# Slot-table construction in the token phase: shared tile one-hots on the Vector engine, weight rows moved from GpSimd to the Scalar engine

A Trainium2 kernel in raw Bass, reviewed for correctness before it was run.

## The reference

~~~python
import numpy as np
import jax
import jax.numpy as jnp
def _softmax(x, axis=-1):
    return jax.nn.softmax(x, axis=axis)
def _gelu(x):
    return jax.nn.gelu(x, approximate=True)
def _silu(x):
    return jax.nn.silu(x)
def _sigmoid(x):
    return jax.nn.sigmoid(x)
def _layernorm(x, axis=-1, eps=1e-05):
    m = jnp.mean(x, axis=axis, keepdims=True)
    v = jnp.var(x, axis=axis, keepdims=True)
    return (x - m) / jnp.sqrt(v + eps)
def _scatter_add(tgt, idx, src, axis=0):
    return tgt.at[idx].add(src)
def _segment_sum(src, seg, n):
    return jax.ops.segment_sum(src, seg, n)
kernel_name = 'mk_gnn_ffn_d1_gnn_r8_1b2186'
def setup_inputs(seed: int=0):
    np.random.seed(seed)
    _w = jnp.asarray
    def _rec_inputs():
        import jax
        import jax.numpy as jnp
        _gk = jax.random.key(seed)
        x = -0.0002117 + 1 * jax.random.normal(jax.random.fold_in(_gk, 1), (6250, 256), jnp.float32)
        src = jax.random.randint(jax.random.fold_in(_gk, 2), (100000,), 0, 6250, jnp.int32)
        dst = jax.random.randint(jax.random.fold_in(_gk, 3), (100000,), 0, 6250, jnp.int32)
        _o = jnp.argsort(dst, stable=True)
        src = src[_o]
        dst = dst[_o]
        return (x, src, dst)
    x, src, dst = _rec_inputs()
    def _L0_gnn_setup():
        import jax, jax.numpy as jnp
        import numpy as np
        NEG = -1000.0
        SLOPE = 0.01
        N_NODES, N_EDGES, D_IN, D_OUT, N_HEADS = (12500, 200000, 256, 64, 4)
        key = jax.random.key(seed)
        k0, k1, k2, k3, k4 = jax.random.split(key, 5)
        h = jax.random.normal(k0, (N_NODES, D_IN), jnp.float32)
        src = jax.random.randint(k1, (N_EDGES,), 0, N_NODES)
        dst = jax.random.randint(k2, (N_EDGES,), 0, N_NODES)
        W = jax.random.normal(k3, (N_HEADS, D_IN, D_OUT), jnp.float32) / np.sqrt(D_IN)
        att = jax.random.normal(k4, (N_HEADS, 2 * D_OUT), jnp.float32) / np.sqrt(2.0 * D_OUT)
        return {'h': h, 'W': W, 'att': att, 'src': src, 'dst': dst}
    _L0_gnn_all = _L0_gnn_setup()
    _L0_gnn_in = {k: v for k, v in _L0_gnn_all.items() if k in ('W', 'att')}
    del _L0_gnn_all
    def _L0_ffn_setup():
        import jax, jax.numpy as jnp
        import numpy as np
        E = 8
        K = 2
        D = 256
        H = 512
        DOUT = 256
        EPS = 1e-05
        key = jax.random.key(seed)
        ks = jax.random.split(key, 9)
        s = 0.02
        return {'x': jax.random.normal(ks[0], (4, 1024, D), jnp.float32), 'gamma': 1.0 + 0.05 * jax.random.normal(ks[1], (D,), jnp.float32), 'beta': 0.05 * jax.random.normal(ks[2], (D,), jnp.float32), 'Wr': 0.01 * jax.random.normal(ks[3], (D, E), jnp.float32), 'br': jnp.zeros((E,), jnp.float32), 'W1': s * jax.random.normal(ks[4], (E, D, H), jnp.float32), 'b1': s * jax.random.normal(ks[5], (E, H), jnp.float32), 'W2': s * jax.random.normal(ks[6], (E, H, DOUT), jnp.float32), 'b2': s * jax.random.normal(ks[7], (E, DOUT), jnp.float32)}
    _L0_ffn_all = _L0_ffn_setup()
    _L0_ffn_in = {k: v for k, v in _L0_ffn_all.items() if k in ('gamma', 'beta', 'Wr', 'br', 'W1', 'b1', 'W2', 'b2')}
    del _L0_ffn_all
    return {'x': x, 'src': src, 'dst': dst, 'L0_gnn_W': _L0_gnn_in['W'], 'L0_gnn_att': _L0_gnn_in['att'], 'L0_ffn_gamma': _L0_ffn_in['gamma'], 'L0_ffn_beta': _L0_ffn_in['beta'], 'L0_ffn_Wr': _L0_ffn_in['Wr'], 'L0_ffn_br': _L0_ffn_in['br'], 'L0_ffn_W1': _L0_ffn_in['W1'], 'L0_ffn_b1': _L0_ffn_in['b1'], 'L0_ffn_W2': _L0_ffn_in['W2'], 'L0_ffn_b2': _L0_ffn_in['b2']}
def reference(x, src, dst, L0_gnn_W, L0_gnn_att, L0_ffn_gamma, L0_ffn_beta, L0_ffn_Wr, L0_ffn_br, L0_ffn_W1, L0_ffn_b1, L0_ffn_W2, L0_ffn_b2):
    import jax
    import jax.numpy as jnp
    def _L0_gnn_ref(h, W, att, src, dst):
        import jax, jax.numpy as jnp
        import numpy as np
        NEG = -1000.0
        SLOPE = 0.01
        N_NODES, N_EDGES, D_IN, D_OUT, N_HEADS = (12500, 200000, 256, 64, 4)
        N = h.shape[0]
        H, _, F = W.shape
        z = jnp.einsum('nd,hdf->nhf', h, W)
        a_src, a_dst = (att[:, :F], att[:, F:])
        es = jnp.einsum('nhf,hf->nh', z, a_src)
        ed = jnp.einsum('nhf,hf->nh', z, a_dst)
        e = jax.nn.leaky_relu(es[src] + ed[dst], SLOPE)
        e = jnp.where(e == 0.0, NEG, e)
        m = jax.ops.segment_max(e, dst, num_segments=N)
        m = jnp.where(jnp.isfinite(m), m, 0.0)
        ex = jnp.exp(e - m[dst])
        denom = jax.ops.segment_sum(ex, dst, num_segments=N)
        safe = jnp.where(denom[dst] > 0.0, denom[dst], 1.0)
        alpha = ex / safe
        out = jax.ops.segment_sum(alpha[:, :, None] * z[src], dst, num_segments=N)
        return out.reshape(N, H * F)
    def _L0_ffn_ref(x, gamma, beta, Wr, br, W1, b1, W2, b2):
        import jax, jax.numpy as jnp
        import numpy as np
        E = 8
        K = 2
        D = 256
        H = 512
        DOUT = 256
        EPS = 1e-05
        mu = jnp.mean(x, axis=-1, keepdims=True)
        var = jnp.mean(jnp.square(x - mu), axis=-1, keepdims=True)
        xn = (x - mu) * jax.lax.rsqrt(var + EPS) * gamma + beta
        logits = jnp.einsum('bsd,de->bse', xn, Wr) + br
        top_vals, top_idx = jax.lax.top_k(logits, K)
        w = jax.nn.softmax(top_vals, axis=-1)
        w_full = jnp.einsum('bsk,bske->bse', w, jax.nn.one_hot(top_idx, E, dtype=w.dtype))
        y = jnp.zeros(x.shape[:-1] + (DOUT,), x.dtype)
        for e in range(E):
            h = jax.nn.gelu(jnp.einsum('bsd,dh->bsh', xn, W1[e]) + b1[e], approximate=False)
            y_e = jnp.einsum('bsh,hd->bsd', h, W2[e]) + b2[e]
            y = y + y_e * w_full[..., e, None]
        return y
    x = x + _L0_gnn_ref(_layernorm(x, axis=-1), L0_gnn_W, L0_gnn_att, src, dst)
    x = x + _L0_ffn_ref(_layernorm(x, axis=-1)[None], L0_ffn_gamma, L0_ffn_beta, L0_ffn_Wr, L0_ffn_br, L0_ffn_W1, L0_ffn_b1, L0_ffn_W2, L0_ffn_b2)[0]
    return x
_drawn_inputs = setup_inputs
def setup_inputs(seed=0):
    import zlib
    import numpy as np
    out = dict(_drawn_inputs(seed))
    spreads = {'L0_ffn_br': (0.0, 0.1)}
    factors = {'L0_ffn_gamma': 6.339, 'L0_ffn_beta': 5.221, 'L0_ffn_b1': 8.0, 'L0_ffn_b2': 4.402}
    for name, (base, spread) in spreads.items():
        noise = np.random.default_rng([zlib.crc32(name.encode()), seed]).standard_normal(out[name].shape)
        drawn = base * np.exp(spread * noise) if base else spread * noise
        out[name] = jnp.asarray(drawn.astype(out[name].dtype))
    for name, factor in factors.items():
        out[name] = (out[name] * factor).astype(out[name].dtype)
    return out
~~~

## The kernel before

This version passed the check below.

Parts that the change does not touch are left out, as marked.

~~~python
from contextlib import ExitStack
import concourse.bass as bass
from concourse import mybir
P = 128
F32 = mybir.dt.float32
I32 = mybir.dt.int32
ALU = mybir.AluOpType
ACT = mybir.ActivationFunctionType
AX_X = mybir.AxisListType.X
DVE_ONLY = (mybir.EngineType.DVE,)
PE_ONLY = (mybir.EngineType.PE,)
WHY_IN_RANGE = "the table is clamped on the chip to the buffer's range"
N_NODES, N_EDGES = 6250, 100000
D = 256
HEADS, HD = 4, 64
HB = HD + 1
ROW = HEADS * HB + HEADS
E, TOPK, HID = 8, 2, 512
NT = -(-N_NODES // P) + 1
NP = NT * P
PAD_ROW = (NT - 1) * P
ET = -(-N_EDGES // P)
PAD_DST = 8191
SB = 32
NB = -(-(ET + NT - 2) // SB)
NB += NB % 2
STEPS = NB * SB
SJ = -(-(STEPS + 1) // P)
SP = SJ * P
ST_ = (TOPK * N_NODES + E * (P - 1)) // P
XB = 4
ST_ += -ST_ % XB
STX = ST_ + XB
SLOTS = ST_ * P
BIG = 1e30
EPS = 1e-5
SLOPE, NEG = 0.01, -1000.0
class Chain:
    def __init__(self, eng, sem, base=0):
        self.eng, self.sem, self.base, self.n = eng, sem, base, 0
    def __call__(self, ins):
        self.n += 1
        ins.then_inc(self.sem, 1)
        self.eng.wait_ge(self.sem, self.base + self.n)
class Mem:
    def __init__(self, nc, ctx):
        self.nc, self.ctx = nc, ctx
    def sb(self, name, shape, dt=F32):
        return self.ctx.enter_context(self.nc.sbuf_tensor(name, shape, dt))
    def ps(self, name, shape):
        return self.ctx.enter_context(self.nc.psum_tensor(name, shape, F32))
    def sem(self, name):
        return self.ctx.enter_context(self.nc.semaphore(name))
    def sems(self, name, n):
        return [self.sem(f"{name}{i}") for i in range(n)]
def constants_phase(nc, K):
    with ExitStack() as ctx:
        m = Mem(nc, ctx)
        made = m.sem("const_made")
        block = ctx.enter_context(nc.Block())
        @block.gpsimd
        def _(pool):
            link = Chain(pool, made)
            link(nc.gpsimd.memset(K["ident"][:], 0.0))
            link(nc.gpsimd.affine_select(out=K["ident"][:], in_=K["ident"][:], compare_op=ALU.not_equal, fill=1.0,
                                         base=0, pattern=[[-1, P]], channel_multiplier=1))
            link(nc.gpsimd.iota(K["iota_row"][:], pattern=[[1, P]], base=0, channel_multiplier=0,
                                allow_small_or_imprecise_dtypes=True))
            link(nc.gpsimd.iota(K["iota_col"][:], pattern=[[0, 1]], base=0, channel_multiplier=1,
                                allow_small_or_imprecise_dtypes=True))
            link(nc.gpsimd.memset(K["ones"][:], 1.0))
            link(nc.gpsimd.memset(K["eps"][:], EPS))
def step_table_phase(nc, K, dram, src, dst):
    CH = ET // 2
    with ExitStack() as ctx:
        m = Mem(nc, ctx)
        ends = m.sb("tile_ends", [1, 2, ET], I32)
        tiles = m.sb("tile_ends_node_tile", [1, 2, ET])
        row = m.sb("cum_and_shift", [1, 2, ET])
        cb = m.sb("cum_and_shift_all", [P, 2, ET])
        one_row = m.sb("one_row", [1, ET])
        junk = m.sb("junk", [P, ET])
        iota_e = m.sb("iota_e", [P, ET])
        s_col = m.sb("s_col", [P, SJ])
        e_col, d_col, n_col = m.sb("e_col", [P, SJ]), m.sb("d_col", [P, SJ]), m.sb("n_col", [P, SJ])
# ... lines 86 to 99 left out
        turned, copied, rep_in = m.sem("turned"), m.sem("turn_copied"), m.sem("flags_rep_in")
        ctx.enter_context(nc.allow_non_contiguous_dma(reason="one word for an edge tile or a step, once"))
        block = ctx.enter_context(nc.Block())
        e_dram, n_dram, flag_dram = dram["step_edge_tile"], dram["step_node_tile"], dram["flags"]
        @block.sync
        def _(sp):
# ... lines 106 to 112 left out
            for at in (0, SP + 1):
                sp.dma_start(e_dram[at:at + 1].rearrange("(a b) -> a b", b=1), last_tile[:]).then_inc(tbl_out, 16)
            sp.dma_start(n_dram[0:SP].rearrange("(j p) -> p j", p=P), n_int[:]).then_inc(tbl_out, 16)
            sp.wait_ge(tbl_out, 64)
# ... lines 117 to 131 left out
        def _(pool):
            nc.gpsimd.iota(iota_e[:], pattern=[[1, ET]], base=0, channel_multiplier=0,
                           allow_small_or_imprecise_dtypes=True).then_inc(pool_c, 1)
            nc.gpsimd.iota(s_col[:], pattern=[[P, SJ]], base=0, channel_multiplier=1,
                           allow_small_or_imprecise_dtypes=True).then_inc(pool_c, 1)
            nc.gpsimd.memset(last_tile[:], ET - 1).then_inc(pool_c, 1)
            pool.wait_ge(idx_in, 48)
            pool.wait_ge(e_done, 1)
# ... lines 140 to 163 left out
        def _(dve):
# ... lines 165 to 173 left out
            link(v.tensor_tensor(row[0:1, 1, :], row[0:1, 0, :], row[0:1, 1, :], ALU.subtract))
            v.tensor_tensor(row[0:1, 1, :], row[0:1, 1, :], tiles[0:1, 0, :], ALU.subtract).then_inc(row_done, 1)
            dve.wait_ge(bc_done, 1)
            for a in range(2):
# ... lines 178 to 206 left out
def chain_table_phase(nc, K):
    with ExitStack() as ctx:
# ... lines 209 to 214 left out
        def _(pe):
            pe.wait_ge(first_done, 1)
            nc.tensor.matmul(pf[:, 0:NB], K["ones"][0:1, :], first[:], start=True, stop=True).then_inc(f_bc, 1)
        @block.vector
        def _(dve):
# ... lines 220 to 228 left out
def mean_and_rstd(nc, dve, link, stats, mean, rstd, tmp, var_ready, std_ready, n):
# ... lines 230 to 238 left out
    link(v.tensor_tensor(tmp, tmp, half[:, :, 1, 2], ALU.add))
    v.tensor_scalar(rstd, tmp, 1.0 / D, None, ALU.mult).then_inc(var_ready, 1)
    dve.wait_ge(std_ready, n)
    link(v.reciprocal(rstd, rstd))
def node_phase(nc, K, dram, x, W, att):
    ZC = HEADS * HD
    CHUNKS = 5
    TC = NT // CHUNKS
    ZT = TC // 2
    with ExitStack() as ctx:
# ... lines 249 to 285 left out
        def _(pool):
            nc.gpsimd.memset(K["acc"][:], 0.0).then_inc(acc_zero, 1)
            pool.wait_ge(acc_zero, 1)
        @block.tensor
        def _(pe):
            pe.wait_ge(w_s, 16 * (HEADS + 1))
            pe.wait_ge(K["setup"], 1)
            nc.tensor.matmul(a_ps[:], K["ones"][0:1, :], att_in[:], start=True, stop=True).then_inc(att_bc, 1)
            pe.wait_ge(w_ready, 1)
            def turn(t, u):
# ... lines 296 to 316 left out
        def _(act):
            act.wait_ge(var_ready, 1)
            nc.scalar.activation(rstd[:], rstd[:], ACT.Sqrt, bias=K["eps"][:, 0:1]).then_inc(std_ready, 1)
            act.wait_ge(ln_ready, 1)
            def normalise(t, u):
# ... lines 322 to 337 left out
        def _(dve):
# ... lines 339 to 352 left out
            for c in range(CHUNKS):
                dve.wait_ge(x_in[c], 16)
                with dve.Fori(0, 2) as i:
                    for q in range(ZT):
                        t = i * ZT + (c * TC + q)
# ... lines 358 to 363 left out
            def take_rows(i):
                for u in range(2):
                    if not isinstance(i, int):
                        dve.wait_ge(z_out[u], i * 16)
                    for q in range(ZT):
# ... lines 369 to 374 left out
                        v.tensor_copy(K["ed"][:, bass.ds(t, 1), :].rearrange("p a h -> p (a h)"),
                                      z_ps[:, b, ZC + HEADS:ZC + 2 * HEADS]).then_inc(z_free, 1)
                    dve.wait_ge(zch, i * (2 * TC) + (2 * (u + 1) * ZT))
                    dve.sem_inc(z_copied, 1)
            take_rows(0)
            with dve.Fori(1, CHUNKS) as i:
                take_rows(i)
            dve.wait_ge(z_free, NT + 2)
def lasting(nc, ctx):
    m = Mem(nc, ctx)
    return {
        "ident": m.sb("ident", [P, P]), "iota_row": m.sb("iota_row", [P, P]), "iota_col": m.sb("iota_col", [P, 1]),
        "ones": m.sb("ones", [P, P]), "eps": m.sb("eps", [P, 1]), "setup": m.sem("setup"),
        "acc": m.sb("acc", [P, NT, HEADS * HB]),
    }
def graph_tables(nc, ctx):
    m = Mem(nc, ctx)
    return {
        "step_node": m.sb("step_node", [1, 1 + STEPS + SB], I32),
        "loc_dst": m.sb("loc_dst", [P, SP]),
        "src_idx": m.sb("src_idx", [P, SP], I32),
        "reset_fwd": m.sb("reset_fwd", [P, NB, P]),
        "reset_bwd": m.sb("reset_bwd", [P, NB, P]),
        "whole": m.sb("whole", [P, 2, NB]),
        "goes_on": m.sb("goes_on", [1, NB]), "first_node": m.sb("first_node", [P, NB]),
        "ed": m.sb("ed", [P, NT, HEADS]),
    }
def expert_buffers(nc, ctx):
    m = Mem(nc, ctx)
    return {
        "w1": m.sb("w1_all", [P, 2, E * HID]), "w2": m.sb("w2_all", [P, 4, E * D]),
        "b1": m.sb("b1_all", [P, E * HID]), "b2": m.sb("b2_all", [P, E * D]), "weights_in": m.sem("weights_in"),
        "tile_expert": m.sb("tile_expert", [1, STX], I32),
        "slot_token": m.sb("slot_token", [P, STX], I32), "slot_weight": m.sb("slot_weight", [P, STX]),
    }
def edge_phase(nc, K, dram):
    G4 = SB // 4
    S8 = SB // 8
    HK = HEADS * (SB + 1)
    YG = 4
    Y = 2 * YG
    GROUPS = SB // YG
    with ExitStack() as ctx:
# ... lines 418 to 451 left out
        BUILD = {0: (1, 3), 4: (2, 0), 6: (2, 1), 7: (2, 2)}
        SCORES, MAXIMA, CHAINS, ENTER, FIRST = 2, 3, 4, 5, 7
        TURN = {0: (1, "D2 D3 T4 T5"), 1: (1, "D4 T6 D5 T7"), 2: (1, "D6 D7"),
                5: (2, "T0 T1"), 6: (2, "D0 D1"), 7: (2, "T2 T3")}
        T_SCORES, T_ENDS, T_ENTER, T_WEIGHTS = 3, 4, 5, 6
# ... lines 457 to 460 left out
        def _(pool):
            Q = SB // 4
# ... lines 463 to 588 left out
        def _(dve):
            v = nc.vector
            PER = 14
            def reset(o, b):
                return K[("reset_fwd", "reset_bwd")[o]][:, bass.ds(b, 1), :].rearrange("p a i -> p (a i)")
            def build_onehots(b, u, g):
                loc = K["loc_dst"][:, bass.ds(b * SB + g * 8, 8)]
                v.tensor_tensor(onehot[:, u, g * 8:(g + 1) * 8, :],
                                loc.unsqueeze(2).broadcast_to([P, 8, P]),
                                K["iota_row"][:].unsqueeze(1).broadcast_to([P, 8, P]),
                                ALU.is_equal).then_inc(oh_built, 1)
            def scores(b, u, link, gathered):
                link(v.tensor_copy(whole_now[:], K["whole"][:, :, bass.ds(b, 1)].rearrange("p o b -> p (o b)")))
# ... lines 602 to 635 left out
            def exponents(b, link):
# ... lines 637 to 643 left out
                dve.wait_ge(g_done, b + 1)
                v.tensor_scalar(g4[:], g4[:], 1.0, None, ALU.subtract).then_inc(gm_ready, 1)
                link(v.tensor_tensor(top, fwd[:], bwd[:], ALU.max))
                v.tensor_tensor(top, e_ps[:, 0:P], top, ALU.subtract).then_inc(x_ready, 1)
            def first_scale(b, link):
                dve.wait_ge(gm_bc, b + 1)
                link(v.tensor_scalar(node_scale[:], small[:, 0:HEADS], K["first_node"][:, bass.ds(b, 1)], 1.0,
                                     ALU.mult, ALU.add))
            def move_last(b, u, node, linked):
# ... lines 653 to 655 left out
                dve.wait_ge(dmain, linked)
            def load_nodes(at, n):
                return nc.values_load_multi_w_load_instructions(
                    K["step_node"][0:1, bass.ds(at, n)], engines=DVE_ONLY, min_val=0, max_val=NT - 1,
                    skip_runtime_bounds_check_because=WHY_IN_RANGE)[1]
            def weigh(b, u, g):
                dve.wait_ge(mm_done, b * SB + (g + 1) * YG)
                ks = slice(g * YG, (g + 1) * YG)
                v.tensor_tensor(y[:, g % 2].rearrange("p s (h f) -> p s h f", h=HEADS),
                                rows[:, u, ks, 0:HEADS * HB].rearrange("p s (h f) -> p s h f", h=HEADS),
                                wt[:, u, :, ks].rearrange("p h s -> p s h").unsqueeze(3)
                                .broadcast_to([P, YG, HEADS, HB]), ALU.mult).then_inc(y_ready, 1)
                if g % 2 and g > 2:
                    dve.sem_inc(rows_free, 1)
            def move_changed(b, u, nodes, at, first, last):
                for j in range(first, last):
                    with dve.If(nodes[j - at] == nodes[j + 1 - at]):
                        dve.sem_inc(sums_ok, 1)
                    with dve.Else():
# ... lines 675 to 679 left out
                        dve.drain().then_inc(sums_ok, 1)
            def settle(b, u, g, nodes, at):
                first, last = g * YG - 1, (g + 1) * YG - 1
                with dve.If(nodes[first - at] == nodes[last - at]):
# ... lines 684 to 740 left out
            for g in range(3):
                build_onehots(1, 1, g)
            with dve.Fori(0, NB // 2 - 1) as i:
                for u in range(2):
                    steps(i * 2 + u, u, 2, i * (16 * SB) + 16 * SB * (u + 1))
            steps(NB - 2, 0, 1, 16 * SB * (NB // 2))
            steps(NB - 1, 1, 0, None)
            move_last(NB, 1, load_nodes(NB * SB, 1)[0], NB * 2 + 1)
def token_phase(nc, K, M, dram, x, gamma, beta, Wr, br, W1, b1, W2, b2, out):
    CHUNKS = 10
    TC = NT // CHUNKS
    NR = NT * E
    KT = TOPK * NT
    acc = K["acc"]
    with ExitStack() as ctx:
        m = Mem(nc, ctx)
        xin = m.sb("x_chunk", [P, 2, TC, D])
        stats, mean, rstd, tmp = (m.sb("stats2", [P, NT, 6]), m.sb("mean2", [P, NT]), m.sb("rstd2", [P, NT]),
                                  m.sb("ln_tmp2", [P, NT]))
        den, den2 = m.sb("den", [P, NT, HEADS]), m.sb("den2", [P, NT, HEADS])
        att, shift = m.sb("att_out", [P, 2, TC, D]), m.sb("ln_shift", [P, NT])
        gam, bet, br_b = m.sb("gamma_b", [P, D]), m.sb("beta_b", [P, D]), m.sb("br_b", [P, E])
        wr = m.sb("wr", [P, 2, E])
        xT = m.sb("xT2", [P, 2, TC, 2 * P])
        lg, lg2 = m.sb("logits", [P, NT, E]), m.sb("logits2", [P, NT, E])
        iota_e, valid = m.sb("iota_expert", [P, E]), m.sb("valid", [P, NT])
        tok_f = m.sb("token_f", [P, NT])
        best, which = m.sb("best", [P, TOPK, NT]), m.sb("which", [P, TOPK, NT])
        oh, cand = m.sb("expert_oh", [P, TOPK, NT, E]), m.sb("cand", [P, NT, E])
        tot, inc, keep = m.sb("tot", [P, E, KT]), m.sb("inc", [P, E, KT]), m.sb("keep", [P, E, KT])
        jt, gt = m.sb("jt", [P, ST_]), m.sb("gt", [P, E, ST_])
        ntl, ctl, base = m.sb("ntiles", [P, E]), m.sb("cum_tiles", [P, E]), m.sb("slot_base", [P, E])
        rank = m.sb("rank", [P, TOPK, NT, E])
        pos, pos_i = m.sb("pos", [P, TOPK, NT]), m.sb("pos_i", [P, TOPK, NT], I32)
        wgt = m.sb("wgt", [P, TOPK, NT])
        hi, lo, w_of = m.sb("slot_hi", [P, NT, TOPK]), m.sb("slot_lo", [P, NT, TOPK]), m.sb("w_of", [P, NT, TOPK])
        id1, pad1, free = m.sb("token_plus_1", [P, NT]), m.sb("pad_plus_1", [P, 1]), m.sb("free_slot", [P, STX])
        before = m.sb("before", [P, P])
        exp_f = att[0:1].rearrange("a u t d -> a (u t d)")[:, 0:STX * E].rearrange("a (t e) -> a t e", e=E)
        jrow = m.sb("tile_row", [P, STX])
        exp_s = m.sb("tile_expert_s", [1, STX])
        QC = TC * TOPK
        place = [att[:, u].rearrange("p t (a n) -> p (t a) n", n=P) for u in range(2)]
        in_tile = [flat[:, 0:QC * 2 * STX].rearrange("p (q s) -> p q s", q=QC)
                   for flat in (xin[:].rearrange("p u t d -> p (u t d)"), xT[:].rearrange("p u t n -> p (u t n)"))]
        t_ps, l_ps, r_ps = m.ps("t2_ps", [P, 2, 512]), m.ps("l_ps", [P, 2, 512]), m.ps("r_ps", [P, 4, 512])
        small_in, w_in, x_in, x_used = m.sem("small_in"), M["weights_in"], m.sems("x2_in", 2), m.sem("x_used")
        dch, x1_done, x1_out, made = m.sem("dve_t"), m.sem("x1_done"), m.sem("x1_out"), m.sem("made")
        st_done, var_ready, std_ready, ach = m.sem("st_done"), m.sem("var2"), m.sem("std2"), m.sem("att_ch")
        xn_out, xt_done, xt_cp = m.sems("xn2_out", 2), m.sem("xt2_done"), m.sem("xt2_cp")
        l_done, l_free, ex_in, ex_out = m.sem("l_done"), m.sem("l_free"), m.sem("ex_in"), m.sem("ex_out")
        oh_done, r_done, slots_known = m.sem("oh_done"), m.sem("r_done"), m.sem("slots_known")
        ids_built, w_built, sel_used = m.sem("ids_built"), m.sem("w_built"), m.sem("sel_used")
        ln_ready, ln1_done, ln2_done = m.sem("ln_ready"), m.sem("ln1_done"), m.sem("ln2_done")
        gb, norm_c = m.sem("gb"), m.sem("norm_c")
        block = ctx.enter_context(nc.Block())
        TWOS = -(-TC // 2)
        def tile(t):
            return acc[:, bass.ds(t, 1), 0:D].rearrange("p a f -> p (a f)")
        def twos(m):
            return range(2 * m, min(2 * m + 2, TC))
        @block.sync
        def _(sp):
            for u in range(2):
                sp.dma_start(xin[:, u], x[u * TC * P:(u + 1) * TC * P, :].rearrange("(t p) d -> p t d", p=P)
                             ).then_inc(x_in[u], 16)
            for o, a in ((gam, gamma), (bet, beta), (br_b, br)):
                sp.dma_start(o[:], a.rearrange("(o d) -> o d", o=1).broadcast_to([P, a.shape[0]])
                             ).then_inc(small_in, 16)
            sp.dma_start(wr[:], Wr.rearrange("(k p) e -> p k e", p=P)).then_inc(small_in, 16)
# ... lines 811 to 818 left out
            for c in range(CHUNKS - 2, CHUNKS):
                sp.wait_ge(x_used, c + 1)
                store_x1(c)
            with sp.Fori(0, CHUNKS // 2) as i:
                for u in range(2):
                    sp.wait_ge(norm_c, i * 2 + (u + 1))
                    sp.dma_start(dram["xn"][bass.ds((i * 2 + u) * (TC * P), TC * P), :]
                                 .rearrange("(t p) d -> p t d", p=P), xin[:, u]).then_inc(xn_out[u], 16)
            for u in range(2):
                sp.wait_ge(xn_out[u], 16 * (CHUNKS // 2))
            sp.wait_ge(x1_out, 16 * CHUNKS)
        @block.gpsimd
        def _(pool):
            g = nc.gpsimd
            link = Chain(pool, gb)
            kw = dict(allow_small_or_imprecise_dtypes=True)
            link(g.iota(iota_e[:], pattern=[[1, E]], base=0, channel_multiplier=0, **kw))
            link(g.iota(tok_f[:], pattern=[[P, NT]], base=0, channel_multiplier=1, **kw))
            link(g.iota(jt[:], pattern=[[P, ST_]], base=0, channel_multiplier=0, **kw))
            link(g.iota(jrow[:], pattern=[[1, STX]], base=0, channel_multiplier=0, **kw))
            link(g.memset(keep[:], 1.0))
            link(g.memset(keep[:, :, 0:1], 0.0))
            link(g.affine_select(out=before[:], in_=K["ones"][:], compare_op=ALU.is_gt, fill=0.0, base=0,
                                 pattern=[[1, P]], channel_multiplier=-1))
            pool.sem_inc(made, 1)
            pool.wait_ge(slots_known, 1)
            def weights_in_tile(i):
                for u in range(2):
                    if not isinstance(i, int):
                        pool.wait_ge(sel_used, i * 2 + (u - 1))
                    for t in range(TC):
                        for k in range(TOPK):
                            at = i * (2 * TC) + (u * TC + t)
                            ins = g.tensor_scalar(in_tile[u][:, t * TOPK + k, STX:2 * STX], jrow[:],
                                                  hi[:, bass.ds(at, 1), k], w_of[:, bass.ds(at, 1), k],
                                                  ALU.is_equal, ALU.mult)
                    ins.then_inc(w_built, 1)
            weights_in_tile(0)
            with pool.Fori(1, CHUNKS // 2) as i:
                weights_in_tile(i)
        @block.tensor
        def _(pe):
            pe.wait_ge(small_in, 64)
            with pe.Fori(0, CHUNKS // 2) as i:
                for u in range(2):
                    c = i * 2 + u
                    pe.wait_ge(norm_c, c + 1)
                    for n in range(TWOS):
                        pe.wait_ge(xt_cp, c * TWOS + (n + 1))
                        for q, t in enumerate(twos(n)):
                            for k in range(2):
                                mm = nc.tensor.transpose(
# ... lines 871 to 879 left out
                    mm.then_inc(l_done, 1)
            pe.wait_ge(oh_done, 1)
            pe.wait_ge(made, 1)
            for k in range(TOPK):
                rhs = oh[:, k].rearrange("p t e -> p (t e)")
                nc.tensor.matmul(r_ps[:, k, 0:NR], before[:], rhs, start=True, stop=True)
                mm = nc.tensor.matmul(r_ps[:, 2 + k, 0:NR], K["ones"][:], rhs, start=True, stop=True)
            mm.then_inc(r_done, 1)
            def slot_tables(i, start):
                for u in range(2):
                    pe.wait_ge(ids_built, i * 2 + (u + 1))
                    pe.wait_ge(w_built, i * 2 + (u + 1))
                    for q in range(QC):
                        mm = nc.tensor.matmul(l_ps[:, 0, 0:2 * STX], place[u][:, q, :], in_tile[u][:, q, :],
                                              start=(start and u == 0 and q == 0), stop=True, skip_group_check=True)
                    mm.then_inc(sel_used, 1)
            slot_tables(0, True)
            with pe.Fori(1, CHUNKS // 2) as i:
                slot_tables(i, False)
        @block.scalar
        def _(act):
            act.sem_inc(xt_cp, 2)
            for n in range(2):
                act.wait_ge(var_ready, n + 1)
                nc.scalar.activation(rstd[:], rstd[:], ACT.Sqrt, bias=K["eps"][:, 0:1]).then_inc(std_ready, 1)
                act.wait_ge(ln_ready, n + 1)
                if n == 0:
# ... lines 907 to 910 left out
                    for k in range(4):
                        act.dma_start(M["w2"][:, k].rearrange("p (e h) -> p e h", e=E),
                                      W2[:, k * P:(k + 1) * P, :].rearrange("e p h -> p e h")).then_inc(w_in, 16)
                    act.dma_start(M["b1"][:], b1.rearrange("(o e) h -> o (e h)", o=1).broadcast_to([P, E * HID])
                                  ).then_inc(w_in, 16)
                    act.dma_start(M["b2"][:], b2.rearrange("(o e) h -> o (e h)", o=1).broadcast_to([P, E * D])
                                  ).then_inc(w_in, 16)
                    with act.Fori(0, CHUNKS) as c:
                        for q in range(TC):
                            t = c * TC + q
                            nc.scalar.activation(tile(t), tile(t), ACT.Identity, bias=shift[:, bass.ds(t, 1)],
                                                 scale=rstd[:, bass.ds(t, 1)]).then_inc(ln1_done, 1)
            def normalise(c, u):
                act.wait_ge(ach, c + (CHUNKS - 1))
                for q in range(TC):
                    t = c * TC + q
                    nc.scalar.activation(att[:, u, q], tile(t), ACT.Identity, bias=shift[:, bass.ds(t, 1)],
                                         scale=rstd[:, bass.ds(t, 1)]).then_inc(ln2_done, 1)
            def copy_turned(c, u):
                act.wait_ge(l_free, c + 1)
# ... lines 931 to 934 left out
                                   t_ps[:, (u * TWOS + n) % 2, 0:len(ts) * 2 * P]).then_inc(xt_cp, 1)
            normalise(0, 0)
            normalise(1, 1)
            copy_turned(0, 0)
            with act.Fori(1, CHUNKS // 2) as i:
                normalise(i * 2, 0)
                copy_turned(i * 2 - 1, 1)
                normalise(i * 2 + 1, 1)
                copy_turned(i * 2, 0)
            copy_turned(CHUNKS - 1, 1)
            act.wait_ge(ex_in, 1)
            nc.scalar.activation(wgt[:, 1, :], wgt[:, 1, :], ACT.Exp).then_inc(ex_out, 1)
            act.wait_ge(w_in, 16 * 8)
        @block.vector
        def _(dve):
            v = nc.vector
            link = Chain(dve, dch)
            dve.sem_inc(l_free, 2)
            d_in = acc[:].rearrange("p t (h f) -> p t h f", h=HEADS)[:, :, :, HD]
            link(v.tensor_scalar(den2[:], d_in, 0.0, None, ALU.is_le))
            link(v.tensor_tensor(den[:], d_in, den2[:], ALU.add))
            link(v.reciprocal(den[:], den[:]))
            def stats_of(t):
                v.bn_stats(stats[:, bass.ds(t, 1), :].rearrange("p a c -> p (a c)"), tile(t)).then_inc(st_done, 1)
            def rows_of(c):
                return acc[:, bass.ds(c * TC, TC)]
            def layer_norm(n):
                dve.wait_ge(st_done, n * NT)
                mean_and_rstd(nc, dve, link, stats[:], mean[:], rstd[:], tmp[:], var_ready, std_ready, n)
                v.scalar_tensor_tensor(out=shift[:], in0=mean[:], scalar=-1.0, in1=rstd[:], op0=ALU.mult, op1=ALU.mult
                                       ).then_inc(ln_ready, 1)
            with dve.Fori(0, CHUNKS // 2) as i:
                for u in range(2):
                    c = i * 2 + u
                    v.tensor_tensor(att[:, u].rearrange("p t (h f) -> p (t h) f", h=HEADS),
                                    rows_of(c).rearrange("p t (h f) -> p (t h) f", h=HEADS)[:, :, 0:HD],
                                    den[:, bass.ds(c * TC, TC), :].rearrange("p t h -> p (t h)").unsqueeze(2)
                                    .broadcast_to([P, TC * HEADS, HD]), ALU.mult).then_inc(ach, 1)
                    dve.wait_ge(ach, c + 1)
                    dve.wait_ge(x_in[u], i * 16 + 16)
# ... lines 975 to 978 left out
            layer_norm(1)
            with dve.Fori(0, CHUNKS) as c:
                for q in range(TC):
                    dve.wait_ge(ln1_done, c * TC + (q + 1))
# ... lines 983 to 995 left out
            def take_logits(c, u):
                dve.wait_ge(l_done, c + 1)
                v.tensor_tensor(lg[:, bass.ds(c * TC, TC), :], l_ps[:, u, 0:TC * E].rearrange("p (t e) -> p t e", e=E),
                                br_b[:].unsqueeze(1).broadcast_to([P, TC, E]), ALU.add).then_inc(l_free, 1)
            scale_and_shift(0, 0)
            scale_and_shift(1, 1)
# ... lines 1002 to 1008 left out
            dve.wait_ge(made, 1)
            ie = iota_e[:].unsqueeze(1).broadcast_to([P, NT, E])
            link(v.tensor_scalar(valid[:], tok_f[:], float(N_NODES), None, ALU.is_lt))
            for k in range(TOPK):
                src_l = (lg, lg2)[k]
                bk, wk = best[:, k].unsqueeze(2), which[:, k].unsqueeze(2)
                link(v.tensor_reduce(best[:, k], src_l[:], AX_X, ALU.max))
                link(v.tensor_tensor(cand[:], src_l[:], bk.broadcast_to([P, NT, E]), ALU.is_equal))
                link(v.tensor_scalar(cand[:], cand[:], 1.0, -float(E), ALU.subtract, ALU.mult))
                link(v.tensor_tensor(cand[:], cand[:], ie, ALU.add))
                link(v.tensor_reduce(which[:, k], cand[:], AX_X, ALU.min))
                link(v.tensor_tensor(oh[:, k], ie, wk.broadcast_to([P, NT, E]), ALU.is_equal))
                if k == 0:
                    link(v.tensor_scalar(cand[:], oh[:, 0], -BIG, None, ALU.mult))
                    link(v.tensor_tensor(lg2[:], lg[:], cand[:], ALU.add))
                link(v.tensor_tensor(oh[:, k], oh[:, k], valid[:].unsqueeze(2).broadcast_to([P, NT, E]), ALU.mult))
            dve.sem_inc(oh_done, 1)
            v.tensor_tensor(wgt[:, 1, :], best[:, 1, :], best[:, 0, :], ALU.subtract).then_inc(ex_in, 1)
            dve.wait_ge(ex_out, 1)
            link(v.tensor_scalar(wgt[:, 0, :], wgt[:, 1, :], 1.0, None, ALU.add))
            link(v.reciprocal(wgt[:, 0, :], wgt[:, 0, :]))
            link(v.tensor_tensor(wgt[:, 1, :], wgt[:, 1, :], wgt[:, 0, :], ALU.mult))
            dve.wait_ge(r_done, 1)
            for k in range(TOPK):
                link(v.tensor_copy(tot[:, :, k * NT:(k + 1) * NT],
                                   r_ps[:, 2 + k, 0:NR].rearrange("p (t e) -> p e t", e=E)))
            fl = "p e s -> p (e s)"
            link(v.tensor_tensor_scan(inc[:].rearrange(fl), keep[:].rearrange(fl), tot[:].rearrange(fl), 0.0,
                                      ALU.mult, ALU.add))
            link(v.tensor_tensor(gt[:], inc[:, :, KT - 1:KT].broadcast_to([P, E, ST_]),
                                 jt[:].unsqueeze(1).broadcast_to([P, E, ST_]), ALU.is_gt))
            link(v.tensor_reduce(ntl[:], gt[:], AX_X, ALU.add))
            link(v.tensor_tensor_scan(ctl[:], K["ones"][:, 0:E], ntl[:], 0.0, ALU.mult, ALU.add))
            link(v.tensor_tensor(base[:], ctl[:], ntl[:], ALU.subtract))
            link(v.tensor_scalar(base[:], base[:], float(P), None, ALU.mult))
            link(v.tensor_tensor(inc[:], inc[:], tot[:], ALU.subtract))
            link(v.tensor_tensor(inc[:], inc[:], base[:].unsqueeze(2).broadcast_to([P, E, KT]), ALU.add))
            for k in range(TOPK):
                link(v.tensor_tensor(rank[:, k], r_ps[:, k, 0:NR].rearrange("p (t e) -> p t e", e=E),
                                     inc[:, :, k * NT:(k + 1) * NT].rearrange("p e t -> p t e"), ALU.add))
            link(v.tensor_tensor(rank[:], rank[:], oh[:], ALU.mult))
            link(v.tensor_reduce(pos[:], rank[:], AX_X, ALU.add))
            link(v.tensor_tensor(exp_f, ctl[0:1].unsqueeze(1).broadcast_to([1, STX, E]),
                                 jrow[0:1].unsqueeze(2).broadcast_to([1, STX, E]), ALU.is_le))
            link(v.tensor_reduce(exp_s[:], exp_f, AX_X, ALU.add))
            link(v.tensor_scalar(M["tile_expert"][:], exp_s[:], float(E - 1), None, ALU.min))
            link(v.tensor_scalar(tmp[:], valid[:], 0.0, float(STX * P), ALU.is_equal, ALU.mult))
            link(v.tensor_tensor(pos[:], pos[:], tmp[:].unsqueeze(1).broadcast_to([P, TOPK, NT]), ALU.add))
            link(v.tensor_copy(pos_i[:], pos[:]))
            link(v.tensor_scalar(pos_i[:], pos_i[:], 7, None, ALU.arith_shift_right))
            link(v.tensor_copy(hi[:].rearrange("p t k -> p k t"), pos_i[:]))
            link(v.scalar_tensor_tensor(out=lo[:].rearrange("p t k -> p k t"), in0=hi[:].rearrange("p t k -> p k t"),
                                        scalar=-float(P), in1=pos[:], op0=ALU.mult, op1=ALU.add))
            link(v.tensor_copy(w_of[:].rearrange("p t k -> p k t"), wgt[:]))
            link(v.tensor_scalar(id1[:], tok_f[:], 1.0, None, ALU.add))
            link(v.tensor_scalar(pad1[:], K["iota_col"][:, 0:1], float(PAD_ROW + 1), None, ALU.add))
            for u in range(2):
                dve.wait_ge(xn_out[u], 16 * (CHUNKS // 2))
            dve.sem_inc(slots_known, 1)
            def tokens_in_tile(i):
                for u in range(2):
                    if not isinstance(i, int):
                        dve.wait_ge(sel_used, i * 2 + (u - 1))
                    at = i * (2 * TC) + u * TC
                    v.tensor_tensor(place[u], lo[:, bass.ds(at, TC), :].rearrange("p t k -> p (t k)").unsqueeze(2)
                                    .broadcast_to([P, QC, P]),
                                    K["iota_row"][:].unsqueeze(1).broadcast_to([P, QC, P]), ALU.is_equal)
                    for t in range(TC):
                        for k in range(TOPK):
                            ins = v.tensor_scalar(in_tile[u][:, t * TOPK + k, 0:STX], jrow[:],
                                                  hi[:, bass.ds(at + t, 1), k], id1[:, bass.ds(at + t, 1)],
                                                  ALU.is_equal, ALU.mult)
                    ins.then_inc(ids_built, 1)
            tokens_in_tile(0)
            with dve.Fori(1, CHUNKS // 2) as i:
                tokens_in_tile(i)
            dve.wait_ge(sel_used, CHUNKS)
            link(v.tensor_scalar(free[:], l_ps[:, 0, 0:STX], 0.0, pad1[:, 0:1], ALU.is_equal, ALU.mult))
            link(v.scalar_tensor_tensor(out=free[:], in0=l_ps[:, 0, 0:STX], scalar=-1.0, in1=free[:], op0=ALU.add,
                                        op1=ALU.add))
            link(v.tensor_copy(M["slot_token"][:], free[:]))
            link(v.tensor_copy(M["slot_weight"][:], l_ps[:, 0, STX:2 * STX]))
def expert_phase(nc, K, M, dram, out):
    tok, wgt = M["slot_token"], M["slot_weight"]
    with ExitStack() as ctx:
# ... lines 1094 to 1106 left out
        block = ctx.enter_context(nc.Block())
        @block.gpsimd
        def _(pool):
            g = nc.gpsimd
            def gather(t, u, n):
                g.tensor_copy(g_idx[:, u:u + 1], tok[:, bass.ds(t, 1)]).then_inc(ic, 1)
# ... lines 1113 to 1191 left out
        def _(dve):
# ... lines 1193 to 1211 left out
            with dve.Fori(0, ST_ // XB) as i:
                ex = experts(i * XB, XB + 1)
                for u in range(XB):
# ... lines 1215 to 1224 left out
                    dve.wait_ge(y_ps_free, t + 3)
                    v.tensor_scalar(ysb[:, u], ysb[:, u], wgt[:, bass.ds(t, 1)], None, ALU.mult).then_inc(ysb_done, 1)
def build(nc, x, src, dst, W, att, gamma, beta, Wr, br, W1, b1, W2, b2, out):
    def scratch(name, shape, dt):
        return nc.dram_tensor(name, shape, dt, kind="Internal").ap()
# ... lines 1230 to 1234 left out
    with ExitStack() as ctx:
        K = lasting(nc, ctx)
# ... lines 1237 to 1243 left out
        M = expert_buffers(nc, ctx)
        token_phase(nc, K, M, dram, x, gamma, beta, Wr, br, W1, b1, W2, b2, out)
        expert_phase(nc, K, M, dram, out)
def kernel(x, src, dst, L0_gnn_W, L0_gnn_att, L0_ffn_gamma, L0_ffn_beta, L0_ffn_Wr, L0_ffn_br, L0_ffn_W1,
# ... lines 1248 to 1264 left out
    args = [nc.dram_tensor(name, a.shape, mybir.dt.from_np(a.dtype), kind="ExternalInput").ap()
            for name, a in arrays.items()]
    out = nc.dram_tensor("out", (NP, D), F32, kind="ExternalOutput").ap()
# ... lines 1268 to 1271 left out
~~~

## The change

The change speeds up the routing step that turns each token's slot into a per-tile table of token ids and weights. The comparison of `hi` with `jrow` is made once per chunk as one wide Vector instruction into `tile_is`. A second wide multiply then produces the token half of `in_tile`, and ten Scalar activations scaled by `w_of` produce the weight half, which GpSimd used to compute. To find room, `inc` and `keep` become two halves of one buffer, `running`, and `tile_is` reuses it once the ranks are known.

~~~diff
--- before.py
+++ after.py
@@ -69,8 +69,9 @@
             link(nc.gpsimd.iota(K["iota_col"][:], pattern=[[0, 1]], base=0, channel_multiplier=1,
                                 allow_small_or_imprecise_dtypes=True))
             link(nc.gpsimd.memset(K["ones"][:], 1.0))
             link(nc.gpsimd.memset(K["eps"][:], EPS))
+            link(nc.gpsimd.memset(K["zero"][:], 0.0))
 def step_table_phase(nc, K, dram, src, dst):
     CH = ET // 2
     with ExitStack() as ctx:
         m = Mem(nc, ctx)
@@ -383,9 +384,9 @@
 def lasting(nc, ctx):
     m = Mem(nc, ctx)
     return {
         "ident": m.sb("ident", [P, P]), "iota_row": m.sb("iota_row", [P, P]), "iota_col": m.sb("iota_col", [P, 1]),
-        "ones": m.sb("ones", [P, P]), "eps": m.sb("eps", [P, 1]), "setup": m.sem("setup"),
+        "ones": m.sb("ones", [P, P]), "eps": m.sb("eps", [P, 1]), "zero": m.sb("zero", [P, 1]), "setup": m.sem("setup"),
         "acc": m.sb("acc", [P, NT, HEADS * HB]),
     }
 def graph_tables(nc, ctx):
     m = Mem(nc, ctx)
@@ -766,21 +767,23 @@
         iota_e, valid = m.sb("iota_expert", [P, E]), m.sb("valid", [P, NT])
         tok_f = m.sb("token_f", [P, NT])
         best, which = m.sb("best", [P, TOPK, NT]), m.sb("which", [P, TOPK, NT])
         oh, cand = m.sb("expert_oh", [P, TOPK, NT, E]), m.sb("cand", [P, NT, E])
-        tot, inc, keep = m.sb("tot", [P, E, KT]), m.sb("inc", [P, E, KT]), m.sb("keep", [P, E, KT])
+        tot, running = m.sb("tot", [P, E, KT]), m.sb("running", [P, 2, E, KT])
+        inc, keep = running[:, 0], running[:, 1]
         jt, gt = m.sb("jt", [P, ST_]), m.sb("gt", [P, E, ST_])
         ntl, ctl, base = m.sb("ntiles", [P, E]), m.sb("cum_tiles", [P, E]), m.sb("slot_base", [P, E])
         rank = m.sb("rank", [P, TOPK, NT, E])
         pos, pos_i = m.sb("pos", [P, TOPK, NT]), m.sb("pos_i", [P, TOPK, NT], I32)
         wgt = m.sb("wgt", [P, TOPK, NT])
         hi, lo, w_of = m.sb("slot_hi", [P, NT, TOPK]), m.sb("slot_lo", [P, NT, TOPK]), m.sb("w_of", [P, NT, TOPK])
-        id1, pad1, free = m.sb("token_plus_1", [P, NT]), m.sb("pad_plus_1", [P, 1]), m.sb("free_slot", [P, STX])
+        id1, pad1, free = m.sb("token_plus_1", [P, NT, TOPK]), m.sb("pad_plus_1", [P, 1]), m.sb("free_slot", [P, STX])
         before = m.sb("before", [P, P])
         exp_f = att[0:1].rearrange("a u t d -> a (u t d)")[:, 0:STX * E].rearrange("a (t e) -> a t e", e=E)
         jrow = m.sb("tile_row", [P, STX])
         exp_s = m.sb("tile_expert_s", [1, STX])
         QC = TC * TOPK
+        tile_is = running[:].rearrange("p a e s -> p (a e s)")[:, 0:QC * STX].rearrange("p (q s) -> p q s", q=QC)
         place = [att[:, u].rearrange("p t (a n) -> p (t a) n", n=P) for u in range(2)]
         in_tile = [flat[:, 0:QC * 2 * STX].rearrange("p (q s) -> p q s", q=QC)
                    for flat in (xin[:].rearrange("p u t d -> p (u t d)"), xT[:].rearrange("p u t n -> p (u t n)"))]
         t_ps, l_ps, r_ps = m.ps("t2_ps", [P, 2, 512]), m.ps("l_ps", [P, 2, 512]), m.ps("r_ps", [P, 4, 512])
@@ -788,9 +791,9 @@
         dch, x1_done, x1_out, made = m.sem("dve_t"), m.sem("x1_done"), m.sem("x1_out"), m.sem("made")
         st_done, var_ready, std_ready, ach = m.sem("st_done"), m.sem("var2"), m.sem("std2"), m.sem("att_ch")
         xn_out, xt_done, xt_cp = m.sems("xn2_out", 2), m.sem("xt2_done"), m.sem("xt2_cp")
         l_done, l_free, ex_in, ex_out = m.sem("l_done"), m.sem("l_free"), m.sem("ex_in"), m.sem("ex_out")
-        oh_done, r_done, slots_known = m.sem("oh_done"), m.sem("r_done"), m.sem("slots_known")
+        oh_done, r_done, tile_oh = m.sem("oh_done"), m.sem("r_done"), m.sem("tile_one_hots")
         ids_built, w_built, sel_used = m.sem("ids_built"), m.sem("w_built"), m.sem("sel_used")
         ln_ready, ln1_done, ln2_done = m.sem("ln_ready"), m.sem("ln1_done"), m.sem("ln2_done")
         gb, norm_c = m.sem("gb"), m.sem("norm_c")
         block = ctx.enter_context(nc.Block())
@@ -835,28 +838,13 @@
             link(g.iota(iota_e[:], pattern=[[1, E]], base=0, channel_multiplier=0, **kw))
             link(g.iota(tok_f[:], pattern=[[P, NT]], base=0, channel_multiplier=1, **kw))
             link(g.iota(jt[:], pattern=[[P, ST_]], base=0, channel_multiplier=0, **kw))
             link(g.iota(jrow[:], pattern=[[1, STX]], base=0, channel_multiplier=0, **kw))
-            link(g.memset(keep[:], 1.0))
+            link(g.memset(keep, 1.0))
             link(g.memset(keep[:, :, 0:1], 0.0))
             link(g.affine_select(out=before[:], in_=K["ones"][:], compare_op=ALU.is_gt, fill=0.0, base=0,
                                  pattern=[[1, P]], channel_multiplier=-1))
             pool.sem_inc(made, 1)
-            pool.wait_ge(slots_known, 1)
-            def weights_in_tile(i):
-                for u in range(2):
-                    if not isinstance(i, int):
-                        pool.wait_ge(sel_used, i * 2 + (u - 1))
-                    for t in range(TC):
-                        for k in range(TOPK):
-                            at = i * (2 * TC) + (u * TC + t)
-                            ins = g.tensor_scalar(in_tile[u][:, t * TOPK + k, STX:2 * STX], jrow[:],
-                                                  hi[:, bass.ds(at, 1), k], w_of[:, bass.ds(at, 1), k],
-                                                  ALU.is_equal, ALU.mult)
-                    ins.then_inc(w_built, 1)
-            weights_in_tile(0)
-            with pool.Fori(1, CHUNKS // 2) as i:
-                weights_in_tile(i)
         @block.tensor
         def _(pe):
             pe.wait_ge(small_in, 64)
             with pe.Fori(0, CHUNKS // 2) as i:
@@ -943,8 +931,23 @@
                 copy_turned(i * 2, 0)
             copy_turned(CHUNKS - 1, 1)
             act.wait_ge(ex_in, 1)
             nc.scalar.activation(wgt[:, 1, :], wgt[:, 1, :], ACT.Exp).then_inc(ex_out, 1)
+            def weights_in_tile(i):
+                for u in range(2):
+                    act.wait_ge(tile_oh, i * 2 + (u + 1))
+                    if not isinstance(i, int):
+                        act.wait_ge(sel_used, i * 2 + (u - 1))
+                    for t in range(TC):
+                        for k in range(TOPK):
+                            at = i * (2 * TC) + (u * TC + t)
+                            ins = nc.scalar.activation(in_tile[u][:, t * TOPK + k, STX:2 * STX],
+                                                       tile_is[:, t * TOPK + k, :], ACT.Identity,
+                                                       bias=K["zero"][:, 0:1], scale=w_of[:, bass.ds(at, 1), k])
+                    ins.then_inc(w_built, 1)
+            weights_in_tile(0)
+            with act.Fori(1, CHUNKS // 2) as i:
+                weights_in_tile(i)
             act.wait_ge(w_in, 16 * 8)
         @block.vector
         def _(dve):
             v = nc.vector
@@ -1032,18 +1035,18 @@
             for k in range(TOPK):
                 link(v.tensor_copy(tot[:, :, k * NT:(k + 1) * NT],
                                    r_ps[:, 2 + k, 0:NR].rearrange("p (t e) -> p e t", e=E)))
             fl = "p e s -> p (e s)"
-            link(v.tensor_tensor_scan(inc[:].rearrange(fl), keep[:].rearrange(fl), tot[:].rearrange(fl), 0.0,
+            link(v.tensor_tensor_scan(inc.rearrange(fl), keep.rearrange(fl), tot[:].rearrange(fl), 0.0,
                                       ALU.mult, ALU.add))
             link(v.tensor_tensor(gt[:], inc[:, :, KT - 1:KT].broadcast_to([P, E, ST_]),
                                  jt[:].unsqueeze(1).broadcast_to([P, E, ST_]), ALU.is_gt))
             link(v.tensor_reduce(ntl[:], gt[:], AX_X, ALU.add))
             link(v.tensor_tensor_scan(ctl[:], K["ones"][:, 0:E], ntl[:], 0.0, ALU.mult, ALU.add))
             link(v.tensor_tensor(base[:], ctl[:], ntl[:], ALU.subtract))
             link(v.tensor_scalar(base[:], base[:], float(P), None, ALU.mult))
-            link(v.tensor_tensor(inc[:], inc[:], tot[:], ALU.subtract))
-            link(v.tensor_tensor(inc[:], inc[:], base[:].unsqueeze(2).broadcast_to([P, E, KT]), ALU.add))
+            link(v.tensor_tensor(inc, inc, tot[:], ALU.subtract))
+            link(v.tensor_tensor(inc, inc, base[:].unsqueeze(2).broadcast_to([P, E, KT]), ALU.add))
             for k in range(TOPK):
                 link(v.tensor_tensor(rank[:, k], r_ps[:, k, 0:NR].rearrange("p (t e) -> p t e", e=E),
                                      inc[:, :, k * NT:(k + 1) * NT].rearrange("p e t -> p t e"), ALU.add))
             link(v.tensor_tensor(rank[:], rank[:], oh[:], ALU.mult))
@@ -1059,27 +1062,30 @@
             link(v.tensor_copy(hi[:].rearrange("p t k -> p k t"), pos_i[:]))
             link(v.scalar_tensor_tensor(out=lo[:].rearrange("p t k -> p k t"), in0=hi[:].rearrange("p t k -> p k t"),
                                         scalar=-float(P), in1=pos[:], op0=ALU.mult, op1=ALU.add))
             link(v.tensor_copy(w_of[:].rearrange("p t k -> p k t"), wgt[:]))
-            link(v.tensor_scalar(id1[:], tok_f[:], 1.0, None, ALU.add))
+            link(v.tensor_scalar(id1[:], tok_f[:].unsqueeze(2).broadcast_to([P, NT, TOPK]), 1.0, None, ALU.add))
             link(v.tensor_scalar(pad1[:], K["iota_col"][:, 0:1], float(PAD_ROW + 1), None, ALU.add))
             for u in range(2):
                 dve.wait_ge(xn_out[u], 16 * (CHUNKS // 2))
-            dve.sem_inc(slots_known, 1)
             def tokens_in_tile(i):
                 for u in range(2):
                     if not isinstance(i, int):
                         dve.wait_ge(sel_used, i * 2 + (u - 1))
                     at = i * (2 * TC) + u * TC
-                    v.tensor_tensor(place[u], lo[:, bass.ds(at, TC), :].rearrange("p t k -> p (t k)").unsqueeze(2)
-                                    .broadcast_to([P, QC, P]),
+                    def each(a, width):
+                        return a.unsqueeze(2).broadcast_to([P, QC, width])
+                    v.tensor_tensor(place[u], each(lo[:, bass.ds(at, TC), :].rearrange("p t k -> p (t k)"), P),
                                     K["iota_row"][:].unsqueeze(1).broadcast_to([P, QC, P]), ALU.is_equal)
-                    for t in range(TC):
-                        for k in range(TOPK):
-                            ins = v.tensor_scalar(in_tile[u][:, t * TOPK + k, 0:STX], jrow[:],
-                                                  hi[:, bass.ds(at + t, 1), k], id1[:, bass.ds(at + t, 1)],
-                                                  ALU.is_equal, ALU.mult)
-                    ins.then_inc(ids_built, 1)
+                    if u or not isinstance(i, int):
+                        dve.wait_ge(w_built, i * 2 + u)
+                    v.tensor_tensor(tile_is, each(hi[:, bass.ds(at, TC), :].rearrange("p t k -> p (t k)"), STX),
+                                    jrow[:].unsqueeze(1).broadcast_to([P, QC, STX]), ALU.is_equal
+                                    ).then_inc(tile_oh, 1)
+                    dve.wait_ge(tile_oh, i * 2 + (u + 1))
+                    v.tensor_tensor(in_tile[u][:, :, 0:STX], tile_is,
+                                    each(id1[:, bass.ds(at, TC), :].rearrange("p t k -> p (t k)"), STX), ALU.mult
+                                    ).then_inc(ids_built, 1)
             tokens_in_tile(0)
             with dve.Fori(1, CHUNKS // 2) as i:
                 tokens_in_tile(i)
             dve.wait_ge(sel_used, CHUNKS)
~~~

## The check

The check is the build for the chip, then a run in the instruction-level simulator with its race detector on. The run must end, and the outputs must be finite and agree with the reference within bounds. The ways it can end:

A. it passes
B. a data race: two accesses to the same memory (SBUF, PSUM or DRAM) that nothing orders, a PSUM bank conflict among them
C. a semaphore race: a wait that different increments can meet, or an increment or clear that is not ordered with a wait and can change what the wait sees
D. deadlock or hang: instructions wait on each other for ever, whether the build finds the cycle, the simulator stops, or the run times out
E. NaN or inf turns up in an output or on the way
F. wrong values: finite, but they differ from the reference by more than the check allows
G. a read of memory that was never written or still holds another tile's data, or an access out of bounds
H. the build refuses the kernel: no space, an operand or instruction that the hardware rules do not allow, or a check of the builder such as low-precision accumulation
I. the chip stops the program with an error

## The review, before the run

Constants: NT = 50, TC = 5, QC = 10, ST_ = 108, STX = 112, KT = 100. There are ten chunks, c = 2i + u.

**`tile_is` (least trusted place).** It needs 10·112 = 1120 floats and `running` holds 2·8·100 = 1600. It therefore covers all of `inc` and part of `keep`.
- The last reads of both are the linked scan and the linked `rank[:, k]` adds. GpSimd's memsets of `keep` precede `made`, which the Vector engine awaited.
- Vector writes chunk c with `.then_inc(tile_oh, 1)`. The Scalar engine waits for `i * 2 + (u + 1)` = c+1, and Vector waits for the same value before its own multiply. Both read-after-write cases are closed.
- For the rewrite at chunk c, `dve.wait_ge(w_built, i * 2 + u)` means c finished weight groups. All Scalar reads of chunk c-1 are then done.
- Vector's own multiply of chunk c-1 also reads `tile_is`, and no semaphore awaits it before the rewrite. Both instructions sit in one in-order queue, with the `place[u]` compare between them. The write follows an earlier read rather than a pending write, so the stale-read hazard of the Trainium skill's "VectorE: DVE Perf Modes" page does not apply. It is an error only if the detector demands a semaphore for same-engine write-after-read.

**`in_tile[u]`.** Vector writes columns 0:112 of each 224-wide row and Scalar writes 112:224. The bytes are disjoint, although Vector's access is now a strided pattern that interleaves with Scalar's.
- For reuse, both engines wait for `sel_used` ≥ 2i+u-1 = c-1, so the matmuls of chunk c-2 are done.
- On the first trips `in_tile[0]` overlays `xin` and `in_tile[1]` overlays `xT`. Removing `slots_known` is safe because Vector still awaits both `xn_out` semaphores and earlier every `l_done`. Scalar sees that through `tile_oh`.
- The matrix engine waits for both `ids_built` and `w_built` at c+1. Each is incremented by the last instruction of its group, so `place[u]` is covered by the later `ids_built`, as before.

**Counts.** `tile_oh`, `w_built`, `ids_built` and `sel_used` each reach 10, and each has one producing engine. No wait can be met by a mixture of increments.

**Deadlock.** Vector at chunk c needs Scalar's c-1 and the matmuls of c-2. Scalar at c needs Vector's one-hot c and the matmuls of c-2. The matmuls at c need both halves of c. Every edge points to earlier work. Before the first trip Scalar waits after the Exp, and Vector's path from `ex_out` to `tile_oh` needs only `r_done` and `xn_out`, neither of which depends on Scalar there. GpSimd simply finishes early.

**Constants and reads.** `K["zero"]` is filled in the constants block, like `K["eps"]`, before this block begins. `tile_is` and both halves of `in_tile` are fully written before use.

**Shapes.** `w_of[:, bass.ds(at, 1), k]` is [P, 1], like the scale used in `normalise`. `id1` becomes [P, 50, 2], so the `(t k)` flattening matches `hi` and `lo`. `inc` and `keep` are now plain access patterns, and every shown use drops `[:]` consistently.

**Numerics.** The id product is 0 or 1 times an id of at most 6400, exact in fp32. Identity gives w·1+0 or w·0+0 with finite weights. Padding tokens have `hi` ≥ 112 and match no column.

**Space.** Summing the shown tensors gives 53,544 for the lasting set, 91,456 for the expert buffers and 66,940 for the token phase. That is about 211,940 bytes per partition before and 212,144 after. The Trainium skill's "SBUF — State Buffer" page leaves about 208 KiB, which is 212,992 bytes. With 32-byte rounding the total is about 212,576. It is tight but fits. The edge phase gains only `zero`, and its other buffers are not shown in full.

**PSUM.** No PSUM access or flag changes.

Chances: A 85%, B 6%, C 1%, D 1%, E 1%, F 2%, G 1%, H 3%, I 0%.

Forecast: A

## The result

The version failed with a data race.

~~~text
RaceCondition: Single-core race (core 0)
WRITE(running) without proper synchronization with prior op READ(running) which is DVE instruction #1596, but this WRITE is only synchronized with DVE instructions through #1595.
Prior Instruction I-8139 : DVE TensorTensor wait:S[tile_one_hots]>=1 out=[dt.float32@x_chunk_set:[[2560, 128], [224, 10], [1, 112]]] in=[dt.float32@running_set:[[1600, 128], [1, 1120]], dt.float32@token_plus_1_set:[[100, 128], [1, 10], [0, 112]]] op=AluOpType.mult  update:S[ids_built]++1
Current Instruction I-8142 : DVE TensorTensor wait:S[w_built]>=1 out=[dt.float32@running_set:[[1600, 128], [1, 1120]]] in=[dt.float32@slot_hi_set+10:[[100, 128], [1, 10], [0, 112]], dt.float32@tile_row_set:[[112, 128], [0, 10], [1, 112]]] op=AluOpType.is_equal  update:S[tile_one_hots]++1
~~~

## The repair

A later version passed the same check. Against the failing version:

~~~diff
--- before.py
+++ after.py
@@ -1071,18 +1071,19 @@
                 for u in range(2):
                     if not isinstance(i, int):
                         dve.wait_ge(sel_used, i * 2 + (u - 1))
                     at = i * (2 * TC) + u * TC
                     def each(a, width):
                         return a.unsqueeze(2).broadcast_to([P, QC, width])
                     v.tensor_tensor(place[u], each(lo[:, bass.ds(at, TC), :].rearrange("p t k -> p (t k)"), P),
                                     K["iota_row"][:].unsqueeze(1).broadcast_to([P, QC, P]), ALU.is_equal)
                     if u or not isinstance(i, int):
+                        dve.wait_ge(ids_built, i * 2 + u)
                         dve.wait_ge(w_built, i * 2 + u)
                     v.tensor_tensor(tile_is, each(hi[:, bass.ds(at, TC), :].rearrange("p t k -> p (t k)"), STX),
                                     jrow[:].unsqueeze(1).broadcast_to([P, QC, STX]), ALU.is_equal
                                     ).then_inc(tile_oh, 1)
                     dve.wait_ge(tile_oh, i * 2 + (u + 1))
                     v.tensor_tensor(in_tile[u][:, :, 0:STX], tile_is,
                                     each(id1[:, bass.ds(at, TC), :].rearrange("p t k -> p (t k)"), STX), ALU.mult
                                     ).then_inc(ids_built, 1)
             tokens_in_tile(0)
~~~

## Why

The fault is the reuse of `tile_is`, which lies in `running`. In each trip of `tokens_in_tile`, Vector writes `tile_is` with the `ALU.is_equal` compare that raises `tile_oh`. It then reads it with the `ALU.mult` instruction that raises `ids_built`. The next chunk's compare overwrites the same 1120 floats, and no wait covers that multiply.

The two instructions in the message can be placed. I-8139 waits for `tile_one_hots` >= 1 and writes `x_chunk`, which holds `in_tile[0]`; it is the multiply of chunk 0. I-8142 waits for `w_built` >= 1 and reads `slot_hi` from offset 10. With `at = i * (2 * TC) + u * TC` = 5 and two entries per token, that is chunk 1 (i = 0, u = 1). So chunk 1's compare writes `running` while chunk 0's multiply may still be reading it, as far as the semaphores show.

Take c = 2i + u. These are the waits Vector has passed before the compare of chunk c, and what each proves about Vector's own past:

- `dve.wait_ge(tile_oh, i * 2 + (u + 1))`, passed in chunk c-1, proves that the compare of chunk c-1 finished.
- `dve.wait_ge(w_built, i * 2 + u)` proves that Scalar's group c-1 finished. That group had waited for `tile_oh` = c and, from group 2 on, for `sel_used` = c-2, which lies further back, so it too reaches back to the compare of chunk c-1, not to the multiply after it.
- `dve.wait_ge(sel_used, i * 2 + (u - 1))`, from chunk 2 on, proves that the matmuls of chunk c-2 finished. They had waited for `ids_built` = c-1, which is the multiply of chunk c-2.

The multiply of chunk c-1 is thus the one reader left out. The message says the same: the read is DVE #1596, and the write is synchronized with DVE only through #1595. The compare precedes the multiply directly in the code, so #1595 is most likely that compare, though the tool does not name it. By the same count every chunk from 1 to 9 has the gap. The report shows only the first.

The repair is one line, `dve.wait_ge(ids_built, i * 2 + u)`, placed before the compare. Vector alone raises `ids_built`, once per chunk, and the multiply of chunk c-1 takes it to c. The wait for c therefore proves that the multiply has completed. It cannot hang, because that multiply was issued earlier in the same queue. The guard `if u or not isinstance(i, int)` skips it for chunk 0, which has no earlier multiply.

This cures the fault in the check's terms. It adds a true completion edge between the read and the overwrite, and no check is switched off. The `w_built` wait beside it stays necessary, since it covers Scalar's reads of `tile_is`.

The move of the weight rows to Scalar, `K["zero"]`, the two-entry `id1` and the removal of `slots_known` have no part in the fault. All are unchanged in the version that passed, as is the overlay of `tile_is` on `inc` and `keep`. The overlay gives the buffer its reported name, but a separate single buffer would have the same gap (not run).

The evidence does not settle whether the values in the failing version would have been right. The run stopped at the race.

## On a chip

Nothing shown measures this case on a chip. The Trainium skill's "VectorE: DVE Perf Modes" page reports stale data for an unwaited same-engine read after a write and says one intervening Vector operation removes it; it reports no hazard for a write after an earlier instruction's read. Here the `place[u]` compare, 1280 elements per partition, stands between the two, so harm looks unlikely, but that is an inference.

## The review in hindsight

The review found the exact pair of instructions. It wrote: "Vector's own multiply of chunk c-1 also reads `tile_is`, and no semaphore awaits it before the rewrite." It even named the condition: "It is an error only if the detector demands a semaphore for same-engine write-after-read." It then gave B 6% and forecast A.

The step that failed was to close the gap with "Both instructions sit in one in-order queue". That is an argument about the engine, while the stated check includes a race detector. The review judged it likely, without citing anything in the code, that the detector takes program order on one engine as ordering.

The code gave a strong hint. `Chain` makes an engine wait for its own last instruction. In the printed slot-table code Vector reads the buffers it soon rewrites, `cand` and `inc` among them, in `link(...)` calls, so each such read is awaited before the rewrite. For those buffers the version that passed did not lean on queue order. The new lines also show the asymmetry: Vector waits for its own `tile_oh`, yet nowhere for its own `ids_built`.

The remaining counts, the space estimate and the deadlock reasoning agree with the repaired run, which passed with those lines unchanged.

## What to carry to other kernels

When a change makes one engine reuse a single scratch buffer over trips, list every reader of the old contents, the engine's own instructions included, and name the semaphore value that proves each has finished. About the waiting engine's own past, a wait on another engine proves only what that other engine had itself waited for, which may stop one instruction short of the last local read. In this run the race detector did not accept queue order on the Vector engine for a write after a read, even with another instruction in between.
